# A change to a kernel

A Trainium2 kernel in Tile for eight cores. Each change is traced through the code before it is run; then its result is given, and at the end why.

## The inputs

From the reference program:

~~~python
kernel_name = 'mk_metaformer_d1_conv_nchw128_661d36'
_drawn_inputs = setup_float32
def setup_float32(seed: int = 0):
    np.random.seed(seed)
    _w = jnp.asarray
    def _rec_inputs():
        import jax
        import jax.numpy as jnp
        _gk = jax.random.key(0)
        x = 7.22e-05 + 1 * jax.random.normal(jax.random.fold_in(_gk, 1), (16, 128, 64, 64), jnp.float32)
        return x
    x = _rec_inputs()
    def _L0_conv_setup():
        import jax, jax.numpy as jnp
        import numpy as np
        from jax import lax
        DN = ('NCHW', 'OIHW', 'NCHW')
        key = jax.random.key(0)
        k1, k2, k3 = jax.random.split(key, 3)
        B, C, H, W = (16, 128, 64, 64)
        hid, ker = (128, 3)
        x = jax.random.normal(k1, (B, C, H, W), dtype=jnp.float32)
        W_is = jax.random.normal(k2, (4 * hid, C, 1, ker), dtype=jnp.float32) * 0.02
        b_is = jnp.zeros((4 * hid,), dtype=jnp.float32)
        W_ss = jax.random.normal(k3, (4 * hid, hid, 1, ker), dtype=jnp.float32) * 0.02
        b_ss = jnp.zeros((4 * hid,), dtype=jnp.float32)
        return {'x': x, 'W_is': W_is, 'b_is': b_is, 'W_ss': W_ss, 'b_ss': b_ss}
    _L0_conv_all = _L0_conv_setup()
    _L0_conv_in = {k: v for k, v in _L0_conv_all.items() if k in ('W_is', 'b_is', 'W_ss', 'b_ss', )}
    del _L0_conv_all
    def _L0_ffn_setup():
        import jax, jax.numpy as jnp
        import numpy as np
        BN_EPS = 1e-05
        key = jax.random.key(0)
        k1, k2, k3 = jax.random.split(key, 3)
        B, T, I, H = (64, 2048, 128, 128)
        x = jax.random.normal(k1, (B, T, I), dtype=jnp.float32)
        W = jax.random.normal(k2, (H, I), dtype=jnp.float32) * (1.0 / np.sqrt(I))
        V = jnp.linalg.qr(jax.random.normal(k3, (H, H), dtype=jnp.float32))[0]
        gamma = jnp.ones((H,), dtype=jnp.float32)
        beta = jnp.zeros((H,), dtype=jnp.float32)
        return {'x': x, 'W': W, 'V': V, 'gamma': gamma, 'beta': beta}
    _L0_ffn_all = _L0_ffn_setup()
    _L0_ffn_in = {k: v for k, v in _L0_ffn_all.items() if k in ('W', 'V', 'gamma', 'beta', )}
    del _L0_ffn_all
    return {
        "x": x,
        "L0_conv_W_is": _L0_conv_in["W_is"],
        "L0_conv_b_is": _L0_conv_in["b_is"],
        "L0_conv_W_ss": _L0_conv_in["W_ss"],
        "L0_conv_b_ss": _L0_conv_in["b_ss"],
        "L0_ffn_W": _L0_ffn_in["W"],
        "L0_ffn_V": _L0_ffn_in["V"],
        "L0_ffn_gamma": _L0_ffn_in["gamma"],
        "L0_ffn_beta": _L0_ffn_in["beta"],
    }
def setup_float32(seed=0):
    import zlib
    import numpy as np
    out = dict(_drawn_inputs(seed))
    spreads = {'L0_conv_b_is': (0.0, 0.1),
     'L0_conv_b_ss': (0.0, 0.1),
     'L0_ffn_gamma': (1.0, 0.551),
     'L0_ffn_beta': (0.0, 0.41)}
    factors = {'L0_conv_W_ss': 4.143}
    for name, (base, spread) in spreads.items():
        noise = np.random.default_rng([zlib.crc32(name.encode()), seed]).standard_normal(out[name].shape)
        drawn = base * np.exp(spread * noise) if base else spread * noise
        out[name] = jnp.asarray(drawn.astype(out[name].dtype))
    for name, factor in factors.items():
        out[name] = (out[name] * factor).astype(out[name].dtype)
    return out
def setup_inputs():
    return {k: jnp.asarray(v).astype(jnp.bfloat16) for k, v in setup_float32(0).items()}
~~~

## The kernel

This version passes the check below.

~~~python
import concourse.bass as bass
from concourse import mybir
from concourse.libnrt import PhysicalAddress, get_dma_mask_from_physical, logical_to_physical_core_id
from concourse.masks import make_identity
BF = mybir.dt.bfloat16
F32 = mybir.dt.float32
ALU = mybir.AluOpType
ACTF = mybir.ActivationFunctionType
ET = mybir.EngineType
NB = 2
HR, WC = 64, 64
NT = HR * WC
HP = 68
XP = 66
WARM = 6
L = 8
ST = 1024
SC = ST // L
STREAMS = [(b, t0) for b in range(NB) for t0 in range(0, NT, ST)]
PIECES = [(0, 0, 1024), (0, 1024, 1024), (0, 2048, 2048), (1, 0, 2048), (1, 2048, 2048)]
def input_shard_spec():
    return {"x": (("core_a", "core_b", "hbm"), None, None, None)}
def kernel(tc, ins, outs):
    nc = tc.nc
    x_d = ins["x"].rearrange("b c h w -> c b (h w)")
    out_d = outs[0].rearrange("b c h w -> b c (h w)")
    pid = nc.partition_id()
    with (
        tc.sbuf_pool(name="const", bufs=1) as cp,
        tc.sbuf_pool(name="big", bufs=1) as bp,
        tc.sbuf_pool(name="work", bufs=2) as wp,
        tc.psum_pool(name="ps", bufs=1) as pp,
        tc.tile_pool(name="dram", bufs=2, space=bass.MemoryType.DRAM) as dp,
    ):
        X = bp.tile([128, NB, NT], BF, name="X")
        XY = bp.tile([128, NB, HR, XP], BF, name="XY")
        H = bp.tile([128, NB, HR, HP], BF, name="H")
        TH = bp.tile([128, NB, NT + WARM], BF, name="TH")
        GA = bp.tile([128, 7, NB * NT], BF, name="GA")
        Yv = XY[:].rearrange("p b h w -> p (b h w)")
        def load_x(eng, b, lo, hi):
            eng.dma_start(out=X[:, b, lo:hi], in_=x_d[:, b, lo:hi])
        wis = GA[:, 0, 0:1536].rearrange("p (g c k) -> p g c k", g=4, k=3)
        wss = GA[:, 0, 1536:3072].rearrange("p (g c k) -> p g c k", g=4, k=3)
        wis_d = ins["L0_conv_W_is"].rearrange("(g o) c u k -> o g (c u) k", g=4)
        wss_d = ins["L0_conv_W_ss"].rearrange("(g o) c u k -> o g (c u) k", g=4)
        bias2 = cp.tile([128, 2, 4], BF, name="bias2")
        wv = cp.tile([128, 2, 128], BF, name="wv")
        gb = cp.tile([128, 2], BF, name="gb")
        load_x(nc.sync, 0, 0, 512)
        nc.scalar.dma_start(out=wis, in_=wis_d)
        load_x(nc.sync, 1, 0, 512)
        nc.scalar.dma_start(out=wss, in_=wss_d)
        nc.sync.dma_start(out=bias2[:, 0, :], in_=ins["L0_conv_b_is"].rearrange("(g o) -> o g", g=4))
        nc.sync.dma_start(out=bias2[:, 1, :], in_=ins["L0_conv_b_ss"].rearrange("(g o) -> o g", g=4))
        for b in range(NB):
            load_x(nc.sync, b, 512, 1536)
        for b in range(NB):
            load_x(nc.sync, b, 1536, 4096)
        nc.sync.dma_start(out=wv[:, 0, :], in_=ins["L0_ffn_W"][:, :])
        nc.sync.dma_start(out=wv[:, 1, :], in_=ins["L0_ffn_V"][:, :])
        nc.sync.dma_start(out=gb[:, 0:1], in_=ins["L0_ffn_gamma"].rearrange("(o u) -> o u", u=1))
        nc.sync.dma_start(out=gb[:, 1:2], in_=ins["L0_ffn_beta"].rearrange("(o u) -> o u", u=1))
        warm = cp.tile([128, 1], F32, name="warm")
        nc.vector.memset(warm[:], 0.0)
        nc.scalar.activation(warm[:], warm[:], ACTF.Sigmoid)
        ident = cp.tile([128, 128], BF, name="ident")
        make_identity(nc, ident[:])
        cen = cp.tile([128, 128], BF, name="cen")
        nc.vector.tensor_scalar(out=cen[:], in0=ident[:], scalar1=1.0 / 128, scalar2=None, op0=ALU.subtract)
        nident = cp.tile([128, 128], BF, name="nident")
        nc.vector.tensor_scalar(out=nident[:], in0=ident[:], scalar1=-1.0, scalar2=None, op0=ALU.mult)
        onec = cp.tile([128, 1], BF, name="onec")
        nc.vector.memset(onec[:], 1.0 / 128)
        mhalf = cp.tile([128, 8], F32, name="mhalf")
        nc.vector.memset(mhalf[:], -0.5)
        bm = cp.tile([128, 4, 128], BF, name="bm")
        nc.vector.memset(bm[:], 0.0)
        nc.vector.memset(XY[:, :, :, 0:2], 0.0)
        nc.vector.memset(XY[96:128, :, 0:8, 2:66], 1.0)
        nc.gpsimd.memset(H[:, :, :, 0:2], 0.0)
        nc.gpsimd.memset(H[:, :, :, 66:68], 0.0)
        ones = cp.tile([1, 512], BF, name="ones")
        nc.vector.memset(ones[:], 1.0)
        for b in range(NB):
            nc.sync.dma_start(out=XY[127:128, b, 8:64, 2:66],
                              in_=ones[:, 0:64].rearrange("p (a w) -> p a w", a=1).to_broadcast([1, 56, 64]))
        for b in range(NB):
            nc.sync.dma_start(out=TH[127:128, b, WARM:].rearrange("p (a w) -> p a w", w=512),
                              in_=ones[:].rearrange("p (a w) -> p a w", a=1).to_broadcast([1, 8, 512]))
        nc.vector.tensor_tensor(out=bm[:, :, 127], in0=bias2[:, 0, :], in1=bias2[:, 1, :], op=ALU.add)
        wT = cp.tile([128, 4, 5, 128], BF, name="wT")
        ptag = ["o0", "g0", "o1", "g1", "a0", "a1"]
        def bank(tag, shape, dt=F32):
            return pp.tile(shape, dt, name=tag)
        def prep_is(g):
            pt = bank(ptag[g % 2], [128, 2, 128])
            for k in range(2):
                nc.tensor.matmul(pt[:, k], wis[:, g, :, k], ident[:], start=(k == 0), stop=False)
                nc.tensor.matmul(pt[:, k], wis[:, g, 127:128, k].to_broadcast([128, 128]), nident[:],
                                 start=False, stop=False)
            nc.tensor.matmul(pt[:, 1], bm[:, g, :], ident[:], start=False, stop=True)
            nc.vector.tensor_copy(out=wT[:, g, 0:2], in_=pt[:])
        def prep_ss(g):
            pt = bank(ptag[2 + g % 2], [128, 8, 128], BF)
            for k in range(3):
                nc.tensor.transpose(pt[:, k, :], wss[:, g, :, k], ident[:])
            nc.scalar.copy(wT[:, g, 2:5], pt[:, 0:3, :])
        def ln_fast(src, dst, eps, n, parts, dtag, rtag):
            q = n // 128
            d = bank(dtag, [128, n])
            nc.tensor.matmul(d[:], cen[:], src, start=True, stop=True)
            sq = wp.tile([128, n], BF, name="sq")
            nc.scalar.activation(sq[:], d[:], ACTF.Square)
            rows = (lambda t: t[0:parts].rearrange("p (a w) -> p a w", w=64)) if len(dst.shape) == 3 else (lambda t: t[0:parts])
            nc.scalar.copy(dst, rows(d[:]))
            v = bank("E", [128, q])
            for j in range(q):
                nc.tensor.matmul(v[:, j:j + 1], sq[:, j * 128:(j + 1) * 128], onec[:], start=True, stop=True)
            ve = wp.tile([128, q], F32, name="vef")
            r = wp.tile([128, q], BF, name="rf")
            nc.vector.tensor_scalar(out=ve[:], in0=v[:], scalar1=eps, scalar2=None, op0=ALU.add)
            nc.gpsimd.tensor_tensor(out=r[:], in0=ve[:], in1=mhalf[:, 0:q], op=ALU.pow)
            rb = bank(rtag, [128, n])
            for j in range(q):
                nc.tensor.matmul(rb[:, j * 128:(j + 1) * 128], r[:, j:j + 1].to_broadcast([128, 128]), ident[:],
                                 start=True, stop=True)
            nc.vector.tensor_tensor(out=dst, in0=dst, in1=rows(rb[:]), op=ALU.mult)
        def xcols(b, r0, nr):
            return X[:, b, r0 * 64:(r0 + nr) * 64]
        def thcols(b, r0, nr):
            return TH[:, b, WARM + r0 * 64:WARM + (r0 + nr) * 64]
        bns = cp.tile([128, 32, 6], F32, name="bns")
        nbn = [0]
        def tok_add(b, r0, nr):
            blk = xcols(b, r0, nr).rearrange("p (a w) -> p a w", w=64)
            nc.gpsimd.tensor_tensor(out=blk, in0=blk, in1=H[:, b, r0:r0 + nr, 2:66], op=ALU.add)
        from collections import defaultdict
        jobs = defaultdict(list)
        def at(step, slot, fn):
            jobs[(step, slot)].append(fn)
        def run(step, slot):
            for fn in jobs.pop((step, slot), []):
                fn()
        def plan_unit(st, kind, s, q, b, r0):
            box = {}
            def f_cen():
                box["d"] = bank("D", [128, 256])
                nc.tensor.matmul(box["d"][:], cen[:], xcols(b, r0, 4), start=True, stop=True)
            def f_sq():
                box["sq"] = wp.tile([128, 256], BF, name="sq")
                nc.scalar.activation(box["sq"][:], box["d"][:], ACTF.Square)
            def f_cp():
                if kind == "x":
                    nc.scalar.copy(XY[0:127, b, r0:r0 + 4, 2:66], box["d"][0:127].rearrange("p (a w) -> p a w", w=64))
                else:
                    nc.scalar.copy(thcols(b, r0, 4)[0:127], box["d"][0:127])
            def f_v():
                box["v"] = bank("E", [128, 2])
                for j in range(2):
                    nc.tensor.matmul(box["v"][:, j:j + 1], box["sq"][:, j * 128:(j + 1) * 128], onec[:],
                                     start=True, stop=True)
            def f_eps():
                if q == 0:
                    st["ve"] = wp.tile([128, 8], F32, name="ve")
                nc.vector.tensor_scalar(out=st["ve"][:, 2 * q:2 * q + 2], in0=box["v"][:],
                                        scalar1=1e-6 if kind == "x" else 1e-5, scalar2=None, op0=ALU.add)
            at(s, "pe1", f_cen)
            at(s, "act1", f_sq)
            at(s, "act2", f_cp)
            at(s + 1, "pe1", f_v)
            at(s + 1, "dve1", f_eps)
        def plan_batch(kind, s, units):
            st = {}
            for q, (b, r0) in enumerate(units):
                plan_unit(st, kind, s + q, q, b, r0)
            n = 2 * len(units)
            def f_pow():
                st["r"] = wp.tile([128, 8], BF, name="r")
                nc.gpsimd.tensor_tensor(out=st["r"][:, 0:n], in0=st["ve"][:, 0:n], in1=mhalf[:, 0:n], op=ALU.pow)
            def f_rt():
                st["rt"] = bank("E", [8, 128])
                nc.tensor.matmul(st["rt"][0:n, :], st["r"][:, 0:n], ident[:], start=True, stop=True)
            def f_rc():
                st["rs"] = wp.tile([8, 128], BF, name="rs")
                nc.scalar.copy(st["rs"][0:n, :], st["rt"][0:n, :])
                st["rd"] = dp.tile([8, 128], BF, name="rd")
                nc.sync.dma_start(out=st["rd"][0:n, :], in_=st["rs"][0:n, :])
                st["rb"] = wp.tile([128, 1024], BF, name="rb")
                nc.sync.dma_start(out=st["rb"][:, 0:n * 128],
                                  in_=st["rd"][0:n, :].rearrange("q t -> (q t)").partition_broadcast(128))
            def f_mul(q, b, r0):
                if kind == "x":
                    blk = XY[0:127, b, r0:r0 + 4, 2:66]
                    rr = st["rb"][0:127, q * 256:(q + 1) * 256].rearrange("p (a w) -> p a w", w=64)
                else:
                    blk = thcols(b, r0, 4)[0:127]
                    rr = st["rb"][0:127, q * 256:(q + 1) * 256]
                nc.gpsimd.tensor_tensor(out=blk, in0=blk, in1=rr, op=ALU.mult)
            e = s + len(units)
            at(e, "pool", f_pow)
            late = 1 if kind == "t" else 0
            at(e + 2 + late, "pe2", f_rt)
            at(e + 2 + late, "act2", f_rc)
            for q, (b, r0) in enumerate(units):
                at(e + 4 + late + q // 2, "pool", lambda q=q, b=b, r0=r0: f_mul(q, b, r0))
            return e + 7
        def plan_wx(s, b, r0, n=4):
            box = {}
            def f_wx():
                box["w"] = bank("E", [128, n * 64])
                nc.tensor.matmul(box["w"][:], wvT[:, 0, :], thcols(b, r0, n), start=True, stop=True)
            def f_bn():
                nc.vector.bn_stats(out=bns[:, nbn[0], :], in_=box["w"][:])
                nbn[0] += 1
            at(s, "pe2", f_wx)
            at(s, "dve2", f_bn)
        cst = [None] * NB
        gates = [None] * NB
        def lstm_is(b, s):
            A = bank(f"a{b}", [128, 2, 64])
            G = bank(f"g{b}", [128, 64])
            O = bank(f"o{b}", [128, 64])
            gates[b] = (A, G, O)
            for g, ap, first, last in ((0, A[:, 0], 1, 0), (1, A[:, 1], 0, 1), (3, G[:], 1, 1), (2, O[:], 1, 1)):
                nc.tensor.matmul(ap, wT[:, g, 1, :], XY[:, b, s, 2:66], start=bool(first), stop=False)
                nc.tensor.matmul(ap, wT[:, g, 0, :], XY[:, b, s, 1:65], start=False, stop=bool(s == 0 and last))
        def lstm_ss(b, s):
            if s == 0:
                return
            A, G, O = gates[b]
            for g, ap, last in ((0, A[:, 0], 0), (1, A[:, 1], 1), (3, G[:], 1), (2, O[:], 1)):
                for k in range(3):
                    nc.tensor.matmul(ap, wT[:, g, 2 + k, :], H[:, b, s - 1, 1 + k:65 + k],
                                     start=False, stop=bool(k == 2 and last))
        live = [dict() for _ in range(NB)]
        def act_ifg(b):
            A, G, O = gates[b]
            m = live[b]
            m["sif"] = wp.tile([128, 2, 64], BF, name=f"sif{b}")
            m["gg"] = wp.tile([128, 64], BF, name=f"gg{b}")
            nc.scalar.activation(m["sif"][:], A[:], ACTF.Sigmoid)
            nc.scalar.activation(m["gg"][:], G[:], ACTF.Tanh)
        def act_o(b):
            m = live[b]
            m["oo"] = wp.tile([128, 64], BF, name=f"oo{b}")
            nc.scalar.activation(m["oo"][:], gates[b][2][:], ACTF.Sigmoid)
        def dve_fi(b, s):
            m = live[b]
            m["ig"] = wp.tile([128, 64], BF, name=f"ig{b}")
            if s:
                m["fc"] = wp.tile([128, 64], F32, name=f"fc{b}")
                nc.vector.tensor_tensor(out=m["fc"][:], in0=m["sif"][:, 1], in1=cst[b][:], op=ALU.mult)
            nc.vector.tensor_tensor(out=m["ig"][:], in0=m["sif"][:, 0], in1=m["gg"][:], op=ALU.mult)
        def dve_add(b, s):
            m = live[b]
            c = wp.tile([128, 64], F32, name=f"c{b}")
            if s:
                nc.vector.tensor_tensor(out=c[:], in0=m["fc"][:], in1=m["ig"][:], op=ALU.add)
            else:
                nc.vector.tensor_copy(out=c[:], in_=m["ig"][:])
            cst[b] = c
        def act_c(b):
            live[b]["th"] = wp.tile([128, 64], BF, name=f"th{b}")
            nc.scalar.activation(live[b]["th"][:], cst[b][:], ACTF.Tanh)
        def dve_h(b, s):
            nc.vector.tensor_tensor(out=H[:, b, s, 2:66], in0=live[b]["oo"][:], in1=live[b]["th"][:], op=ALU.mult)
        for b in range(NB):
            ln_fast(xcols(b, 0, 4), XY[0:127, b, 0:4, 2:66], 1e-6, 256, 127, ("a0", "a1")[b], ("D", "D")[b])
        for g in range(4):
            prep_is(g)
        for g in range(4):
            prep_ss(g)
        for b in range(NB):
            ln_fast(xcols(b, 4, 4), XY[0:127, b, 4:8, 2:66], 1e-6, 256, 127, ("a0", "a1")[b], ("D", "D")[b])
        wvT = cp.tile([128, 2, 128], BF, name="wvT")
        wbox = {}
        wn = cp.tile([128, 1], BF, name="wn")
        bmw = cp.tile([128, 128], BF, name="bmw")
        y0 = cp.tile([128, NB, NT // L], BF, name="y0")
        TAGS = ["a0", "g0", "o0", "a1", "g1", "o1", "D", "E"]
        def prep_w():
            wbox["p"] = bank("E", [128, 2, 128])
            nc.tensor.matmul(wbox["p"][:, 0], wv[:, 0, :], ident[:], start=True, stop=False)
            nc.tensor.matmul(wbox["p"][:, 0], wv[:, 0, 127:128].to_broadcast([128, 128]), nident[:],
                             start=False, stop=False)
            nc.tensor.matmul(wbox["p"][:, 1], wv[:, 1, :], ident[:], start=False, stop=True)
        def prep_wc():
            nc.vector.tensor_scalar(out=wn[:], in0=wv[:, 0, 127:128], scalar1=-1.0, scalar2=None, op0=ALU.mult)
            nc.gpsimd.memset(bmw[:], 0.0)
            nc.gpsimd.memset(y0[:], 0.5)
            for b in range(NB):
                nc.gpsimd.memset(TH[:, b, 0:WARM], 0.0)
            nc.vector.tensor_copy(out=wvT[:], in_=wbox["p"][:])
        def batch_units(k):
            return [(0, 8 * k), (1, 8 * k), (0, 8 * k + 4), (1, 8 * k + 4)]
        plan_batch("x", 0, [(0, 8), (1, 8), (0, 12), (1, 12)])
        for k in range(2, 8):
            plan_batch("x", 8 * (k - 1) - 4, batch_units(k))
        at(8, "pe2", prep_w)
        at(8, "dve2", prep_wc)
        for k in range(7):
            for j, (b, r0) in enumerate(batch_units(k)):
                at(8 * k + 4 + 4 * (j // 2), "pool", lambda b=b, r0=r0: tok_add(b, r0, 4))
            e = plan_batch("t", 8 * (k + 1), batch_units(k))
            for j, (b, r0) in enumerate(batch_units(k)):
                plan_wx(e + j, b, r0)
        ORDER = {ET.PE, ET.Activation, ET.DVE}
        with tc.manual_schedule(engines=ORDER):
            lstm_is(0, 0)
            lstm_is(1, 0)
            for s in range(HR):
                lstm_ss(0, s)
                act_ifg(0)
                act_o(0)
                run(s, "pe1")
                run(s, "act1")
                dve_fi(0, s)
                dve_add(0, s)
                run(s, "dve1")
                lstm_ss(1, s)
                act_ifg(1)
                act_c(0)
                act_o(1)
                dve_fi(1, s)
                dve_h(0, s)
                if s + 1 < HR:
                    lstm_is(0, s + 1) if False else None
                dve_add(1, s)
                old = list(gates)
                if s + 1 < HR:
                    lstm_is(0, s + 1)
                run(s, "pe2")
                run(s, "act2")
                run(s, "dve2")
                gates_b1 = old[1]
                if s + 1 < HR:
                    lstm_is(1, s + 1)
                act_c(1)
                dve_h(1, s)
                run(s, "pool")
        slots = ["pe1", "act1", "dve1", "pe2", "act2", "dve2", "pool"]
        left = sorted(jobs, key=lambda k: (k[0], slots.index(k[1])))
        for key in left:
            run(*key)
        for b in range(NB):
            tok_add(b, 56, 8)
            ln_fast(xcols(b, 56, 8), thcols(b, 56, 8)[0:127], 1e-5, 512, 127, ("a0", "a1")[b], ("g0", "g1")[b])
            wx = bank(("o0", "o1")[b], [128, 512])
            nc.tensor.matmul(wx[:], wvT[:, 0, :], thcols(b, 56, 8), start=True, stop=True)
            for hf in range(2):
                nc.vector.bn_stats(out=bns[:, nbn[0], :], in_=wx[:, hf * 256:(hf + 1) * 256])
                nbn[0] += 1
        mv = cp.tile([128, 3], F32, name="mv")
        nc.vector.memset(mv[:, 0:1], 1.0)
        nc.vector.bn_aggr(out=mv[:, 1:3], in_=bns[:].rearrange("p a b -> p (a b)"))
        allmv = cp.tile([128, 8, 3], F32, name="allmv")
        with tc.collective(replica_groups=[list(range(8))], shared_outs=[allmv[:], GA[:]], sems=1 + len(PIECES)) as cc:
            inc = cc.remote_dma_broadcast_einops(allmv[:], mv[:], remote_sem=cc.sems[0], repeat="R p c -> S p R c")
            cc.wait_inc(cc.sems[0], inc, acquire=[allmv[:]])
            tot = cp.tile([128, 2], F32, name="tot")
            nc.vector.bn_aggr(out=tot[:], in_=allmv[:].rearrange("p r c -> p (r c)"))
            rstd = cp.tile([128, 1], F32, name="rstd")
            ve = cp.tile([128, 1], F32, name="vetot")
            nc.vector.tensor_scalar(out=ve[:], in0=tot[:, 1:2], scalar1=1e-5, scalar2=None, op0=ALU.add)
            nc.gpsimd.tensor_tensor(out=rstd[:], in0=ve[:], in1=mhalf[:, 0:1], op=ALU.pow)
            sc = cp.tile([128, 1], F32, name="sc")
            nc.vector.tensor_tensor(out=sc[:], in0=rstd[:], in1=gb[:, 0:1], op=ALU.mult)
            dg = cp.tile([128, 2, 128], BF, name="dg")
            nc.vector.tensor_scalar(out=dg[:, 0], in0=ident[:], scalar1=sc[:], scalar2=None, op0=ALU.mult)
            nc.vector.scalar_tensor_tensor(out=dg[:, 1], in0=ident[:], scalar=sc[:], in1=dg[:, 0],
                                           op0=ALU.mult, op1=ALU.subtract)
            nc.vector.scalar_tensor_tensor(out=bmw[:, 127:128], in0=tot[:, 0:1], scalar=sc[:], in1=gb[:, 1:2],
                                           op0=ALU.mult, op1=ALU.subtract)
            wps = bank("E", [128, 128])
            for j in range(2):
                nc.tensor.matmul(wps[:], wv[:, 0, :], dg[:, j], start=(j == 0), stop=False)
                nc.tensor.matmul(wps[:], wn[:].to_broadcast([128, 128]), dg[:, j], start=False, stop=False)
            nc.tensor.matmul(wps[:], bmw[:], nident[:], start=False, stop=True)
            wsT = cp.tile([128, 128], BF, name="wsT")
            nc.vector.tensor_copy(out=wsT[:], in_=wps[:])
            YP = NT + L
            HF = H[:, 0].rearrange("p h w -> p (h w)")
            def ycol(b, first):
                base = b * YP + L - 1 + first
                return Yv[:, base:base + (SC - 1) * L + 1:L]
            def ywarm(i, w):
                return HF[:, (2 * i + w % 2) * SC:(2 * i + w % 2 + 1) * SC]
            for i, (b, t0) in enumerate(STREAMS):
                if t0 == 0:
                    nc.gpsimd.memset(HF[:, 2 * i * SC:(2 * i + 1) * SC:SC], 0.0)
                    nc.gpsimd.memset(HF[:, (2 * i + 1) * SC:(2 * i + 1) * SC + 1], 0.0)
            def rnn_step(i, w):
                b, t0 = STREAMS[i]
                p = bank(TAGS[2 * (i % 4) + w % 2], [128, SC])
                tb = t0 + w
                nc.tensor.matmul(p[:], wsT[:], TH[:, b, tb:tb + (SC - 1) * L + 1:L], start=True, stop=False)
                if w == 0:
                    rhs = y0[:, b, t0 // L:t0 // L + SC]
                elif w <= WARM:
                    rhs = ywarm(i, w - 1)
                else:
                    rhs = ycol(b, t0 + w - WARM)
                nc.tensor.matmul(p[:], wvT[:, 1, :], rhs, start=False, stop=True)
                if w < WARM:
                    s0 = 1 if t0 == 0 else 0
                    nc.scalar.activation(ywarm(i, w)[:, s0:], p[:, s0:], ACTF.Sigmoid)
                else:
                    nc.scalar.activation(ycol(b, t0 + w - WARM + 1), p[:], ACTF.Sigmoid)
            def finish(b, t0, n):
                for u in range(t0, t0 + n, ST):
                    nc.vector.tensor_tensor(out=X[:, b, u:u + ST], in0=X[:, b, u:u + ST],
                                            in1=Yv[:, b * YP + L + u:b * YP + L + u + ST], op=ALU.add)
            def send(q):
                b, t0, n = PIECES[q]
                col = b * NT + t0
                for arm in tc.SwitchCoreId([ET.Pool, ET.SP]):
                    rank = arm.logical % 8
                    first = logical_to_physical_core_id(arm.logical - rank, arm.node_id_4, trn_type="TRN2")
                    if rank:
                        dst = PhysicalAddress.from_phys(first, node_id=arm.node_id_4)
                        mask = get_dma_mask_from_physical(int(arm) % 128, first)
                        cc.remote_dma(GA[:, rank - 1, col:col + n], X[:, b, t0:t0 + n], remote_sem=cc.sems[1 + q],
                                      pid=dst.pnc, routing_id=dst.rid, dma_engine_mask=mask)
                    else:
                        total = sum(bin(get_dma_mask_from_physical(
                            logical_to_physical_core_id(arm.logical + r, arm.node_id_4, trn_type="TRN2"), first)).count("1")
                            for r in range(1, 8))
                        nc.sync.dma_start(out=out_d[b, :, t0:t0 + n], in_=X[:, b, t0:t0 + n])
                        cc.wait_inc(cc.sems[1 + q], total, acquire=[GA[:, :, col:col + n]])
                        for r in range(1, 8):
                            nc.sync.dma_start(out=out_d[2 * r + b, :, t0:t0 + n], in_=GA[:, r - 1, col:col + n])
            done = 0
            for i in range(0, len(STREAMS), 2):
                for w in range(WARM + L):
                    rnn_step(i, w)
                    rnn_step(i + 1, w)
                ready = sum(n for _, _, n in PIECES[:done])
                while done < len(PIECES) and ready + PIECES[done][2] <= (i + 2) * ST:
                    finish(*PIECES[done])
                    send(done)
                    ready += PIECES[done][2]
                    done += 1
~~~

## The check

Each version is built for the chip and then run in the instruction-level simulator with its race detector on. The run must end, and the outputs must be finite and agree with the reference within bounds. A version can fail by a data race, a semaphore race, a deadlock, NaN or inf, wrong values, a read of memory that it has not written, or a refusal by the build. The simulator fills memory that was never written with NaN and refuses most reads of bytes that still belong to an earlier tile. Tile gives a tile its slot at its first write; tiles of one tag take their slots in the order in which the code first writes them, while other ready work may be reordered; a deadlock over slots is found when the kernel is built.

## Change 1, to the kernel above

~~~diff
--- before.py
+++ after.py
@@ -24,7 +24,6 @@
     nc = tc.nc
     x_d = ins["x"].rearrange("b c h w -> c b (h w)")
     out_d = outs[0].rearrange("b c h w -> b c (h w)")
-    pid = nc.partition_id()
     with (
         tc.sbuf_pool(name="const", bufs=1) as cp,
         tc.sbuf_pool(name="big", bufs=1) as bp,
@@ -38,8 +37,6 @@
         TH = bp.tile([128, NB, NT + WARM], BF, name="TH")
         GA = bp.tile([128, 7, NB * NT], BF, name="GA")
         Yv = XY[:].rearrange("p b h w -> p (b h w)")
-        def load_x(eng, b, lo, hi):
-            eng.dma_start(out=X[:, b, lo:hi], in_=x_d[:, b, lo:hi])
         wis = GA[:, 0, 0:1536].rearrange("p (g c k) -> p g c k", g=4, k=3)
         wss = GA[:, 0, 1536:3072].rearrange("p (g c k) -> p g c k", g=4, k=3)
         wis_d = ins["L0_conv_W_is"].rearrange("(g o) c u k -> o g (c u) k", g=4)
@@ -47,16 +44,14 @@
         bias2 = cp.tile([128, 2, 4], BF, name="bias2")
         wv = cp.tile([128, 2, 128], BF, name="wv")
         gb = cp.tile([128, 2], BF, name="gb")
-        load_x(nc.sync, 0, 0, 512)
         nc.scalar.dma_start(out=wis, in_=wis_d)
-        load_x(nc.sync, 1, 0, 512)
+        nc.sync.dma_start(out=X[:, :, 0:256], in_=x_d[:, :, 0:256])
         nc.scalar.dma_start(out=wss, in_=wss_d)
         nc.sync.dma_start(out=bias2[:, 0, :], in_=ins["L0_conv_b_is"].rearrange("(g o) -> o g", g=4))
         nc.sync.dma_start(out=bias2[:, 1, :], in_=ins["L0_conv_b_ss"].rearrange("(g o) -> o g", g=4))
-        for b in range(NB):
-            load_x(nc.sync, b, 512, 1536)
-        for b in range(NB):
-            load_x(nc.sync, b, 1536, 4096)
+        nc.sync.dma_start(out=X[:, :, 256:512], in_=x_d[:, :, 256:512])
+        nc.sync.dma_start(out=X[:, :, 512:1536], in_=x_d[:, :, 512:1536])
+        nc.sync.dma_start(out=X[:, :, 1536:4096], in_=x_d[:, :, 1536:4096])
         nc.sync.dma_start(out=wv[:, 0, :], in_=ins["L0_ffn_W"][:, :])
         nc.sync.dma_start(out=wv[:, 1, :], in_=ins["L0_ffn_V"][:, :])
         nc.sync.dma_start(out=gb[:, 0:1], in_=ins["L0_ffn_gamma"].rearrange("(o u) -> o u", u=1))
@@ -66,66 +61,78 @@
         nc.scalar.activation(warm[:], warm[:], ACTF.Sigmoid)
         ident = cp.tile([128, 128], BF, name="ident")
         make_identity(nc, ident[:])
-        cen = cp.tile([128, 128], BF, name="cen")
-        nc.vector.tensor_scalar(out=cen[:], in0=ident[:], scalar1=1.0 / 128, scalar2=None, op0=ALU.subtract)
-        nident = cp.tile([128, 128], BF, name="nident")
-        nc.vector.tensor_scalar(out=nident[:], in0=ident[:], scalar1=-1.0, scalar2=None, op0=ALU.mult)
         onec = cp.tile([128, 1], BF, name="onec")
         nc.vector.memset(onec[:], 1.0 / 128)
         mhalf = cp.tile([128, 8], F32, name="mhalf")
         nc.vector.memset(mhalf[:], -0.5)
         bm = cp.tile([128, 4, 128], BF, name="bm")
         nc.vector.memset(bm[:], 0.0)
+        ones = cp.tile([1, 512], BF, name="ones")
+        nc.vector.memset(ones[:], 1.0)
         nc.vector.memset(XY[:, :, :, 0:2], 0.0)
         nc.vector.memset(XY[96:128, :, 0:8, 2:66], 1.0)
+        cen = cp.tile([128, 128], BF, name="cen")
+        nc.vector.tensor_scalar(out=cen[:], in0=ident[:], scalar1=1.0 / 128, scalar2=None, op0=ALU.subtract)
+        nident = cp.tile([128, 128], BF, name="nident")
+        nc.vector.tensor_scalar(out=nident[:], in0=ident[:], scalar1=-1.0, scalar2=None, op0=ALU.mult)
         nc.gpsimd.memset(H[:, :, :, 0:2], 0.0)
         nc.gpsimd.memset(H[:, :, :, 66:68], 0.0)
-        ones = cp.tile([1, 512], BF, name="ones")
-        nc.vector.memset(ones[:], 1.0)
         for b in range(NB):
             nc.sync.dma_start(out=XY[127:128, b, 8:64, 2:66],
                               in_=ones[:, 0:64].rearrange("p (a w) -> p a w", a=1).to_broadcast([1, 56, 64]))
         for b in range(NB):
             nc.sync.dma_start(out=TH[127:128, b, WARM:].rearrange("p (a w) -> p a w", w=512),
                               in_=ones[:].rearrange("p (a w) -> p a w", a=1).to_broadcast([1, 8, 512]))
-        nc.vector.tensor_tensor(out=bm[:, :, 127], in0=bias2[:, 0, :], in1=bias2[:, 1, :], op=ALU.add)
         wT = cp.tile([128, 4, 5, 128], BF, name="wT")
-        ptag = ["o0", "g0", "o1", "g1", "a0", "a1"]
+        ptag = ["a0", "g0", "a1", "g1"]
         def bank(tag, shape, dt=F32):
             return pp.tile(shape, dt, name=tag)
         def prep_is(g):
-            pt = bank(ptag[g % 2], [128, 2, 128])
+            pt = bank(ptag[g], [128, 2, 128])
             for k in range(2):
                 nc.tensor.matmul(pt[:, k], wis[:, g, :, k], ident[:], start=(k == 0), stop=False)
                 nc.tensor.matmul(pt[:, k], wis[:, g, 127:128, k].to_broadcast([128, 128]), nident[:],
                                  start=False, stop=False)
             nc.tensor.matmul(pt[:, 1], bm[:, g, :], ident[:], start=False, stop=True)
             nc.vector.tensor_copy(out=wT[:, g, 0:2], in_=pt[:])
-        def prep_ss(g):
-            pt = bank(ptag[2 + g % 2], [128, 8, 128], BF)
-            for k in range(3):
-                nc.tensor.transpose(pt[:, k, :], wss[:, g, :, k], ident[:])
-            nc.scalar.copy(wT[:, g, 2:5], pt[:, 0:3, :])
-        def ln_fast(src, dst, eps, n, parts, dtag, rtag):
-            q = n // 128
-            d = bank(dtag, [128, n])
-            nc.tensor.matmul(d[:], cen[:], src, start=True, stop=True)
-            sq = wp.tile([128, n], BF, name="sq")
-            nc.scalar.activation(sq[:], d[:], ACTF.Square)
-            rows = (lambda t: t[0:parts].rearrange("p (a w) -> p a w", w=64)) if len(dst.shape) == 3 else (lambda t: t[0:parts])
-            nc.scalar.copy(dst, rows(d[:]))
-            v = bank("E", [128, q])
-            for j in range(q):
-                nc.tensor.matmul(v[:, j:j + 1], sq[:, j * 128:(j + 1) * 128], onec[:], start=True, stop=True)
-            ve = wp.tile([128, q], F32, name="vef")
-            r = wp.tile([128, q], BF, name="rf")
-            nc.vector.tensor_scalar(out=ve[:], in0=v[:], scalar1=eps, scalar2=None, op0=ALU.add)
-            nc.gpsimd.tensor_tensor(out=r[:], in0=ve[:], in1=mhalf[:, 0:q], op=ALU.pow)
-            rb = bank(rtag, [128, n])
-            for j in range(q):
-                nc.tensor.matmul(rb[:, j * 128:(j + 1) * 128], r[:, j:j + 1].to_broadcast([128, 128]), ident[:],
-                                 start=True, stop=True)
-            nc.vector.tensor_tensor(out=dst, in0=dst, in1=rows(rb[:]), op=ALU.mult)
+        def prep_ss(q):
+            pt = bank(("D", "E")[q], [128, 2, 3, 128], BF)
+            for j in range(2):
+                for k in range(3):
+                    nc.tensor.transpose(pt[:, j, k, :], wss[:, 2 * q + j, :, k], ident[:])
+            if q:
+                at(0, "dve1", lambda: nc.vector.tensor_copy(out=wT[:, 2:4, 2:5], in_=pt[:]))
+            else:
+                at(0, "act1", lambda: nc.scalar.copy(wT[:, 0:2, 2:5], pt[:]))
+        class Fast:
+            def __init__(self, src, dst, eps, dtag, vtag, rtag):
+                self.src, self.dst, self.eps, self.tags = src, dst, eps, (dtag, vtag, rtag)
+            def rows(self, t):
+                return t[0:127].rearrange("p (a w) -> p a w", w=self.dst.shape[-1]) if len(self.dst.shape) == 3 else t[0:127]
+            def centre(self):
+                self.d = bank(self.tags[0], [128, 256])
+                nc.tensor.matmul(self.d[:], cen[:], self.src, start=True, stop=True)
+            def square(self):
+                self.sq = wp.tile([128, 256], BF, name="sq")
+                nc.scalar.activation(self.sq[:], self.d[:], ACTF.Square)
+            def copy(self):
+                nc.scalar.copy(self.dst, self.rows(self.d[:]))
+            def var(self):
+                self.v = bank(self.tags[1], [128, 2])
+                for j in range(2):
+                    nc.tensor.matmul(self.v[:, j:j + 1], self.sq[:, j * 128:(j + 1) * 128], onec[:], start=True, stop=True)
+            def rstd(self):
+                ve = wp.tile([128, 2], F32, name="vef")
+                self.r = wp.tile([128, 2], BF, name="rf")
+                nc.vector.tensor_scalar(out=ve[:], in0=self.v[:], scalar1=self.eps, scalar2=None, op0=ALU.add)
+                nc.gpsimd.tensor_tensor(out=self.r[:], in0=ve[:], in1=mhalf[:, 0:2], op=ALU.pow)
+            def spread(self):
+                self.rb = bank(self.tags[2], [128, 256])
+                for j in range(2):
+                    nc.tensor.matmul(self.rb[:, j * 128:(j + 1) * 128], self.r[:, j:j + 1].to_broadcast([128, 128]),
+                                     ident[:], start=True, stop=True)
+            def scale(self):
+                nc.vector.tensor_tensor(out=self.dst, in0=self.dst, in1=self.rows(self.rb[:]), op=ALU.mult)
         def xcols(b, r0, nr):
             return X[:, b, r0 * 64:(r0 + nr) * 64]
         def thcols(b, r0, nr):
@@ -170,6 +177,32 @@
             at(s, "act2", f_cp)
             at(s + 1, "pe1", f_v)
             at(s + 1, "dve1", f_eps)
+        def plan_single(kind, s, b, r0, rb_step, wx_step=None):
+            st = {}
+            plan_unit(st, kind, s, 0, b, r0)
+            def f_pow():
+                st["r"] = wp.tile([128, 2], BF, name="r2")
+                nc.gpsimd.tensor_tensor(out=st["r"][:], in0=st["ve"][:, 0:2], in1=mhalf[:, 0:2], op=ALU.pow)
+            def f_rb(tag="E"):
+                st["rp"] = bank(tag, [128, 256])
+                for j in range(2):
+                    nc.tensor.matmul(st["rp"][:, j * 128:(j + 1) * 128], st["r"][:, j:j + 1].to_broadcast([128, 128]),
+                                     ident[:], start=True, stop=True)
+            def f_mul():
+                if kind == "x":
+                    blk = XY[0:127, b, r0:r0 + 4, 2:66]
+                    rr = st["rp"][0:127, :].rearrange("p (a w) -> p a w", w=64)
+                else:
+                    blk = thcols(b, r0, 4)[0:127]
+                    rr = st["rp"][0:127, :]
+                nc.vector.tensor_tensor(out=blk, in0=blk, in1=rr, op=ALU.mult)
+            at(s + 1, "pool", f_pow)
+            if rb_step is not None:
+                at(rb_step, "pe2", f_rb)
+                at(rb_step, "dve2", f_mul)
+            if wx_step is not None:
+                plan_wx(wx_step, b, r0)
+            return f_rb, f_mul
         def plan_batch(kind, s, units):
             st = {}
             for q, (b, r0) in enumerate(units):
@@ -205,14 +238,17 @@
             for q, (b, r0) in enumerate(units):
                 at(e + 4 + late + q // 2, "pool", lambda q=q, b=b, r0=r0: f_mul(q, b, r0))
             return e + 7
-        def plan_wx(s, b, r0, n=4):
+        def make_wx(b, r0):
             box = {}
-            def f_wx():
-                box["w"] = bank("E", [128, n * 64])
-                nc.tensor.matmul(box["w"][:], wvT[:, 0, :], thcols(b, r0, n), start=True, stop=True)
+            def f_wx(tag="E"):
+                box["w"] = bank(tag, [128, 256])
+                nc.tensor.matmul(box["w"][:], wvT[:, 0, :], thcols(b, r0, 4), start=True, stop=True)
             def f_bn():
                 nc.vector.bn_stats(out=bns[:, nbn[0], :], in_=box["w"][:])
                 nbn[0] += 1
+            return f_wx, f_bn
+        def plan_wx(s, b, r0):
+            f_wx, f_bn = make_wx(b, r0)
             at(s, "pe2", f_wx)
             at(s, "dve2", f_bn)
         cst = [None] * NB
@@ -265,14 +301,6 @@
             nc.scalar.activation(live[b]["th"][:], cst[b][:], ACTF.Tanh)
         def dve_h(b, s):
             nc.vector.tensor_tensor(out=H[:, b, s, 2:66], in0=live[b]["oo"][:], in1=live[b]["th"][:], op=ALU.mult)
-        for b in range(NB):
-            ln_fast(xcols(b, 0, 4), XY[0:127, b, 0:4, 2:66], 1e-6, 256, 127, ("a0", "a1")[b], ("D", "D")[b])
-        for g in range(4):
-            prep_is(g)
-        for g in range(4):
-            prep_ss(g)
-        for b in range(NB):
-            ln_fast(xcols(b, 4, 4), XY[0:127, b, 4:8, 2:66], 1e-6, 256, 127, ("a0", "a1")[b], ("D", "D")[b])
         wvT = cp.tile([128, 2, 128], BF, name="wvT")
         wbox = {}
         wn = cp.tile([128, 1], BF, name="wn")
@@ -292,23 +320,70 @@
             for b in range(NB):
                 nc.gpsimd.memset(TH[:, b, 0:WARM], 0.0)
             nc.vector.tensor_copy(out=wvT[:], in_=wbox["p"][:])
+        def start():
+            two = lambda t, r0: t[:, :, r0 * 64:(r0 + 2) * 64]
+            F = [Fast(two(X, 2 * i), None, 1e-6, ("o0", "o1")[i], ("D", "E")[i], ("o0", "o1")[i]) for i in range(2)]
+            for i, f in enumerate(F):
+                f.dst = XY[0:127, :, 2 * i:2 * i + 2, 2:66]
+                f.rows = lambda t: t[0:127].rearrange("p (b a w) -> p b a w", b=2, w=64)
+            F += [Fast(xcols(b, 4, 4), XY[0:127, b, 4:8, 2:66], 1e-6, ("D", "E")[b], ("D", "E")[b], "E") for b in range(NB)]
+            for f in F[:2]:
+                f.centre()
+                f.square()
+                f.copy()
+                f.var()
+                f.rstd()
+            nc.vector.tensor_tensor(out=bm[:, :, 127], in0=bias2[:, 0, :], in1=bias2[:, 1, :], op=ALU.add)
+            for g in range(3):
+                prep_is(g)
+            F[0].spread()
+            F[0].scale()
+            prep_is(3)
+            F[1].spread()
+            F[1].scale()
+            for f in F[2:]:
+                f.centre()
+                f.square()
+                f.copy()
+                f.var()
+                f.rstd()
+            lstm_is(0, 0)
+            lstm_is(1, 0)
+            for q in range(2):
+                prep_ss(q)
+            for b, f in enumerate(F[2:]):
+                at(b, "pe2", f.spread)
+                at(b, "dve2", f.scale)
         def batch_units(k):
             return [(0, 8 * k), (1, 8 * k), (0, 8 * k + 4), (1, 8 * k + 4)]
-        plan_batch("x", 0, [(0, 8), (1, 8), (0, 12), (1, 12)])
+        for j, (b, r0) in enumerate([(0, 8), (1, 8), (0, 12), (1, 12)]):
+            plan_single("x", j, b, r0, j + 2)
         for k in range(2, 8):
             plan_batch("x", 8 * (k - 1) - 4, batch_units(k))
         at(8, "pe2", prep_w)
         at(8, "dve2", prep_wc)
-        for k in range(7):
+        for k in range(6):
             for j, (b, r0) in enumerate(batch_units(k)):
                 at(8 * k + 4 + 4 * (j // 2), "pool", lambda b=b, r0=r0: tok_add(b, r0, 4))
             e = plan_batch("t", 8 * (k + 1), batch_units(k))
             for j, (b, r0) in enumerate(batch_units(k)):
-                plan_wx(e + j, b, r0)
+                if k < 5 or j < 2:
+                    plan_wx(e + j + (2 if k == 5 else 0), b, r0)
+        for r0, st, steps in ((48, 53, (56, 57, 58, None)), (52, 57, (59, 60, None, None))):
+            for b in range(NB):
+                at(r0 + 3, "pool", lambda b=b, r0=r0: tok_add(b, r0, 4))
+                plan_single("t", st + b, b, r0, steps[b], steps[2 + b])
+        last = []
+        for b in range(NB):
+            at(59, "pool", lambda b=b: tok_add(b, 56, 4))
+            last.append(plan_single("t", 61 + b, b, 56, None))
+        def tok_add_last(b):
+            blk = xcols(b, 60, 4).rearrange("p (a w) -> p a w", w=64)
+            nc.vector.tensor_tensor(out=blk, in0=blk, in1=H[:, b, 60:64, 2:66], op=ALU.add)
+        at(63, "dve2", lambda: tok_add_last(0))
         ORDER = {ET.PE, ET.Activation, ET.DVE}
         with tc.manual_schedule(engines=ORDER):
-            lstm_is(0, 0)
-            lstm_is(1, 0)
+            start()
             for s in range(HR):
                 lstm_ss(0, s)
                 act_ifg(0)
@@ -339,18 +414,50 @@
                 act_c(1)
                 dve_h(1, s)
                 run(s, "pool")
-        slots = ["pe1", "act1", "dve1", "pe2", "act2", "dve2", "pool"]
-        left = sorted(jobs, key=lambda k: (k[0], slots.index(k[1])))
-        for key in left:
-            run(*key)
-        for b in range(NB):
-            tok_add(b, 56, 8)
-            ln_fast(xcols(b, 56, 8), thcols(b, 56, 8)[0:127], 1e-5, 512, 127, ("a0", "a1")[b], ("g0", "g1")[b])
-            wx = bank(("o0", "o1")[b], [128, 512])
-            nc.tensor.matmul(wx[:], wvT[:, 0, :], thcols(b, 56, 8), start=True, stop=True)
-            for hf in range(2):
-                nc.vector.bn_stats(out=bns[:, nbn[0], :], in_=wx[:, hf * 256:(hf + 1) * 256])
-                nbn[0] += 1
+            tok_add_last(1)
+            F = [Fast(xcols(b, 60, 4), thcols(b, 60, 4)[0:127], 1e-5, f"a{b}", f"g{b}", f"g{b}") for b in range(NB)]
+            W = {u: make_wx(*u) for u in [(0, 44), (1, 44), (1, 48), (0, 52), (1, 52), (0, 56), (1, 56), (0, 60), (1, 60)]}
+            def wx(b, r0, tag):
+                W[b, r0][0](tag)
+            def bn(b, r0):
+                W[b, r0][1]()
+            F[0].centre()
+            F[0].square()
+            last[0][0]("D")
+            last[1][0]("E")
+            F[1].centre()
+            F[1].square()
+            F[0].copy()
+            F[1].copy()
+            last[0][1]()
+            last[1][1]()
+            F[0].var()
+            F[0].rstd()
+            wx(0, 44, "o0")
+            wx(1, 44, "o1")
+            bn(0, 44)
+            F[1].var()
+            F[1].rstd()
+            bn(1, 44)
+            wx(1, 48, "D")
+            bn(1, 48)
+            F[0].spread()
+            F[0].scale()
+            wx(0, 52, "E")
+            wx(1, 52, "o0")
+            bn(0, 52)
+            bn(1, 52)
+            F[1].spread()
+            F[1].scale()
+            wx(0, 60, "o1")
+            wx(0, 56, "D")
+            wx(1, 56, "E")
+            bn(0, 60)
+            bn(0, 56)
+            bn(1, 56)
+            wx(1, 60, "a0")
+            bn(1, 60)
+        assert not jobs, sorted(jobs)
         mv = cp.tile([128, 3], F32, name="mv")
         nc.vector.memset(mv[:, 0:1], 1.0)
         nc.vector.bn_aggr(out=mv[:, 1:3], in_=bns[:].rearrange("p a b -> p (a b)"))
~~~

### Trace

1. The diff, in its order.
   - `pid` is dropped. `load_x` goes, and four two-batch loads write X columns 0:256, 256:512, 512:1536 and 1536:4096.
   - The `ones`, `cen`, `nident` memsets and ops move. The `bm` add moves into `start()`.
   - `ptag` becomes a0, g0, a1, g1. `prep_ss` takes banks D and E, with its copies queued as jobs at (0,"act1") and (0,"dve1").
   - `ln_fast` becomes class `Fast`, with tiles sq, vef, rf and the banks passed as tags.
   - `plan_single` is new (tile r2, bank E). `make_wx` is split out of `plan_wx`.
   - `start()` replaces the prologue, inside the manual schedule. The job plan changes for steps 0 to 5 and 52 to 63.
   - The tail is rewritten over all eight PSUM tags. `assert not jobs` replaces the leftover drain.

2. Is any removed name still read? `pid=dst.pnc` in `remote_dma` is a keyword, and its value comes from `dst`. `load_x` and `ln_fast` have no caller left, since the tail uses `Fast`. `prep_ss` calls `at`, which is defined further down, but `prep_ss` itself runs only from `start()`, after `at` exists. The names hold.

3. Do the loads cover X? The ranges 0:256, 256:512, 512:1536 and 1536:4096 meet end to end for both b. `x_d` is "c b (h w)", so the shapes are [128, 2, n] on both sides and dim 0 alone steps partitions. X is covered.

4. Does the first LayerNorm give the right rows? `two(X, 2*i)` is `X[:, :, r0*64:(r0+2)*64]`, which is [128, 2, 128]: 256 columns with b outer. The output `self.d` is [128, 256]. The element counts match, and the operand's later dims are legal free dims. The dst `XY[0:127, :, 2i:2i+2, 2:66]` is [127, 2, 2, 64], and the overridden `rows` splits 256 into b=2, a=2, w=64. Each 128-column half of sq belongs to one b, and `var` and `spread` keep that order. Rows 0 to 3 are covered by i=0 and 1, and rows 4 to 7 by F[2] and F[3]. Whether the builder compares ranks of rhs and output is not shown by these lines.

5. Sizes: a `prep_ss` tile is 2·3·128 bf16, 1536 bytes, inside a 2 KiB bank. The PSUM tags remain a0, g0, o0, a1, g1, o1, D, E, which makes eight banks, and the pool has `bufs=1`. The Trainium skill's PSUM page gives eight banks per partition, so there is no space trouble.

6. Slots inside `start()`, by tag:
   - o0: F[0].d, then F[0].rb, then the lstm O tile. Square and copy precede spread, and scale precedes `lstm_is(0, 0)`.
   - D: F[0].v, F[2].d, F[2].v, then prep_ss(0).pt. F[2]'s square and copy are written before its `var`, and `rstd` reads v before prep_ss.
   - E: F[1].v, F[3].d, F[3].v, then prep_ss(1).pt.
   - a0, g0, a1, g1: each prep_is tile is copied by the vector engine directly after its matmuls, before `lstm_is`.
   
   Up to the transposes, every reader of an old tile stands before the writer of the next one in the code. Only the two prep_ss tiles leave `start()` with their readers still queued.

7. Who next writes D after prep_ss(0)? The loop at s=0 issues `lstm_ss(0, 0)`, which returns, then `act_ifg(0)`, `act_o(0)`, `run(0, "pe1")`, `run(0, "act1")`. The "pe1" list at step 0 holds the `f_cen` of `plan_single("x", 0, 0, 8, 2)`, from `at(s, "pe1", f_cen)` with s=0. It does `box["d"] = bank("D", [128, 256])` and a matmul into it. That is the one D slot. The matmul must therefore follow the release of prep_ss(0).pt, which needs its last reader, `nc.scalar.copy(wT[:, 0:2, 2:5], pt[:])`.

8. Where does that copy stand on the scalar engine? It is in jobs[(0,"act1")]. Could it be first in that list, so that it frees D before anything depends on the new D? `at` appends, and `run` goes through the list in append order. The loop `for j, (b, r0) in enumerate([(0, 8), ...]): plan_single("x", j, b, r0, j + 2)` runs while planning, before `with tc.manual_schedule(...)`. Its `at(s, "act1", f_sq)` with j=0 is therefore appended first. `start()` runs inside the manual schedule, and prep_ss(0) appends its copy then. The list is [f_sq, copy].

9. The scalar engine's order at step 0 is thus: `act_ifg(0)` (two activations), `act_o(0)`, `f_sq`, prep_ss(0)'s copy. `f_sq` is `nc.scalar.activation(box["sq"][:], box["d"][:], ACTF.Square)`, a read of the new D tile. The waits:
   - f_sq waits for f_cen's matmul (read after write).
   - f_cen's matmul waits for the D slot, hence for prep_ss(0)'s copy.
   - prep_ss(0)'s copy stands behind f_sq on the same engine.
   
   This is a closed ring of three.

10. Can anything open the ring? `ORDER = {ET.PE, ET.Activation, ET.DVE}` is given to `tc.manual_schedule`, so scalar and tensor instructions are kept in written order. The Trainium skill's PSUM page says ScalarE queues are strict FIFO, so the copy cannot overtake f_sq on the chip either. A second slot for D does not exist, with `bufs=1` and one tag per bank. The first writes of D also go in code order: pt in `start()`, then f_cen. The copy has no other path, since it is the only reader of that tile. The ring stays shut on every schedule that honours the written order.

11. Does E have the same fault? prep_ss(1)'s copy is alone at (0,"dve1"), because `plan_unit` puts f_eps at s+1, and no job writes E at step 0 before that slot. F[2].spread takes E at (0,"pe2"), after the vector copy in code. E moves forward.

12. The remaining places, briefly. The bn count: k=0..4 give 20, k=5 gives 2, the (0, 48) single gives 1, and the tail dictionary has 9, for 32, matching `bns`. In the tail, `last[0][0]("D")` follows `F[0].square` in code, and each bank reuse there follows the read of its former tile: o0 (0,44) is read before (1,52), E holds last[1]'s rb until `last[1][1]()`, then (0,52), then (1,56) after `bn(0, 52)`. Bank a0 takes (1,60) after F[0].copy. The latest planned slots reach 63, so the assert finds an empty dict.

13. Weighing. The ring over slot D at step 0 is certain and stands at the beginning of the main loop, ahead of any numeric result. Slot deadlocks are found while the kernel is built. The only rival that could come earlier is an operand check on the [128, 2, 128] moving operand against a [128, 256] output, and no printed line shows such a refusal. The forecast is a deadlock over PSUM tag D among f_cen, f_sq and the deferred weight copy.

Verdict before the run: it deadlocks (chance of passing: 6 in 100).

### Result

The version deadlocked.

~~~text
concourse.bass_interp.DeadlockException: Deadlock detected!
Tile D_291 (needed by I-292, InstMatmult from kernel.py::156) is waiting for a slot of tag 'D' (without tag= or offset=, a tile's tag is its name) of pool 'ps' (bufs=1); all of that tag's slots are held by D_271.
If the tiles on a line above must be live at the same time, raise bufs= for their tag or give some of them another tag.
Core 0, ins I-294, InstActivation from kernel.py::159 deadlocked waiting for instruction I-292, InstMatmult from kernel.py::156 to complete in instruction I-294
Core 0, ins I-295, InstTensorCopy from kernel.py::106 deadlocked waiting for instruction I-294, InstActivation from kernel.py::159 to start in instruction I-295
Core 0, ins I-303, InstActivation from kernel.py::278 deadlocked waiting for instruction I-295, InstTensorCopy from kernel.py::106 to start in instruction I-303
Core 0, ins I-304, InstActivation from kernel.py::279 deadlocked waiting for instruction I-303, InstActivation from kernel.py::278 to start in instruction I-304
Core 0, ins I-306, InstActivation from kernel.py::301 deadlocked waiting for instruction I-304, InstActivation from kernel.py::279 to start in instruction I-306
Core 0, ins I-308, InstActivation from kernel.py::283 deadlocked waiting for instruction I-306, InstActivation from kernel.py::301 to start in instruction I-308
Core 0, ins I-310, InstTensorTensor from kernel.py::290 deadlocked waiting for instruction I-303, InstActivation from kernel.py::278 to complete in instruction I-310
Core 0, ins I-310, InstTensorTensor from kernel.py::290 deadlocked waiting for instruction I-304, InstActivation from kernel.py::279 to complete in instruction I-310
Core 0, ins I-311, InstTensorTensor from kernel.py::303 deadlocked waiting for instruction I-306, InstActivation from kernel.py::301 to complete in instruction I-311
Core 0, ins I-311, InstTensorTensor from kernel.py::303 deadlocked waiting for instruc
~~~

## Trying a fix

Steps 8 and 9 found it. D_291 is the tile of f_cen (I-292), D_271 that of prep_ss(0); f_sq is I-294, and the deferred copy I-295 stands behind it. The repair queues the copy ahead of f_cen, still after the first activations.

~~~diff
--- before.py
+++ after.py
@@ -104,5 +104,5 @@
                 at(0, "dve1", lambda: nc.vector.tensor_copy(out=wT[:, 2:4, 2:5], in_=pt[:]))
             else:
-                at(0, "act1", lambda: nc.scalar.copy(wT[:, 0:2, 2:5], pt[:]))
+                jobs[(0, "pe1")].insert(0, lambda: nc.scalar.copy(wT[:, 0:2, 2:5], pt[:]))
         class Fast:
             def __init__(self, src, dst, eps, dtag, vtag, rtag):
~~~

The copy now precedes f_cen in the code and f_sq on the scalar engine, so D is released by work that waits only for the transposes. It stays behind act_o(0), and wT is first needed at step 1. No tile or byte is added. E already has its copy before its next writer. The risk left is a fault in the later singles or the rewritten tail; their bank orders and the count of 32 statistics hold on a recount. Chance of passing: 85 in 100.

The patched version passed the check.

The patched version passed, so the ring over `D` was the only fault that the check met; it was not run on a chip. The patch cures the fault for the check and keeps the copy deferred past `act_o(0)`, giving up no part of the change. Copying at once in `prep_ss(0)` would be another place, untested, at the price of the deferral.

Two phrases of the forecast are false. "wT is first needed at step 1": `lstm_is(0, 0)` in `start()` already reads `wT[:, g, 1, :]`; only the slices 2:5 wait until step 1. "waits only for the transposes": the copy also stands behind `act_ifg(0)` and `act_o(0)`.

## Why change 1 failed

The deciding rule comes from the code and the message: in a one-slot tag the old tile must be released before the next is written, so its last reader may not stand behind an instruction that waits for the next tile. `manual_schedule` keeps the order as written. In the first kernel `prep_ss` used banks `o1` and `g1`, which kept its tiles out of `D`, and copied at once.

On a chip. The build stops while the instructions are being ordered, so no program exists and nothing reaches a chip.

The trace in hindsight. The forecast of a deadlock was right, by the real cause. Steps 7 to 10 decided it.

Step 1 is false in "steps 0 to 5 and 52 to 63". The removed first batch had `f_rt` at step 6 and `f_mul` at 8 and 9, and the added `tok_add` of rows 48 to 51 sits at step 51.

Step 6's "Only the two prep_ss tiles leave `start()` with their readers still queued" holds for the PSUM tiles only: the `rf` tiles of `F[2]` and `F[3]` in SBUF also leave it with their readers, the `spread` jobs, queued.

The 32 `bn_stats` entries (20 + 2 + 1 + 9) recount correctly. Step 4's doubt about a [128, 2, 128] moving operand is settled: the patched version keeps it, and only the copy's place differs.

To carry over. When a change defers the release of a one-slot tile into a job list run under a manual schedule, check the append order: the releasing read must come before any instruction on its engine that waits for the tag's next tile.
